# A change to a kernel

A Trainium2 kernel in raw Bass. Each change is traced through the code before it is run; then its result is given, and at the end why.

## The inputs

From the reference program:

~~~python
kernel_name = 'mk_decoder_postln_d2_seqx_r8_653d2b'
~~~

The reference program's inputs, by name, type and shape:

~~~text
x: float32 [4, 256, 256]
ctx_512: float32 [4, 256, 64]
L0_attn_q_a_w: float32 [256, 192]
L0_attn_q_a_ln_w: float32 [192]
L0_attn_q_b_w: float32 [192, 6144]
L0_attn_kv_a_w: float32 [256, 128]
L0_attn_kv_a_ln_w: float32 [64]
L0_attn_kv_b_w: float32 [64, 8192]
L0_attn_o_w: float32 [4096, 256]
L0_xattn_Wq: float32 [64, 64]
L0_xattn_Wk: float32 [64, 64]
L0_xattn_gamma_raw: float32 []
L0_ffn_Wr: float32 [256, 7]
L0_ffn_br: float32 [7]
L0_ffn_gate_bias: float32 [7]
L0_ffn_Wup: float32 [7, 256, 256]
L0_ffn_bup: float32 [7, 256]
L0_ffn_Wgate: float32 [7, 256, 256]
L0_ffn_bgate: float32 [7, 256]
L0_ffn_Wdown: float32 [7, 256, 256]
L0_ffn_bdown: float32 [7, 256]
L0_ffn_Wsu: float32 [256, 256]
L0_ffn_bsu: float32 [256]
L0_ffn_Wsg: float32 [256, 256]
L0_ffn_bsg: float32 [256]
L0_ffn_Wsd: float32 [256, 256]
L0_ffn_bsd: float32 [256]
L1_attn_Wqkv: float32 [256, 768]
L1_attn_bqkv: float32 [768]
L1_attn_Wout: float32 [256, 256]
L1_attn_bout: float32 [256]
L1_xattn_W_k: float32 [64, 64]
L1_xattn_b_k: float32 [64]
L1_xattn_ln_gamma: float32 [256]
L1_xattn_ln_beta: float32 [256]
L1_ffn_w_gate: float32 [1024, 256]
L1_ffn_w_up: float32 [1024, 256]
L1_ffn_w_down: float32 [256, 1024]
~~~

## The kernel

This version passes the check below. Parts that the changes do not touch are left out, as marked.

~~~python
from collections import defaultdict, deque
from contextlib import ExitStack
from dataclasses import dataclass
import numpy as np
import concourse.bass as bass
from concourse import mybir
F32 = mybir.dt.float32
F32R = mybir.dt.float32r
U32 = mybir.dt.uint32
I32 = mybir.dt.int32
ALU = mybir.AluOpType
ACT = mybir.ActivationFunctionType
AX = mybir.AxisListType.X
P = 128
B, S, D = 4, 256, 256
T = B * S
NT = T // P
TB = S // P
DC = D // P
HALF = 512
NHALF = T // HALF
TH = HALF // P
CTX = 64
NH, QLR, KVLR, DR, DN, DV = 32, 192, 64, 64, 128, 128
QREST = QLR - P
# ... lines 26 to 33 left out
NE = E_ROUTED + 1
# ... lines 35 to 48 left out
HT = HID // P
MT = 2
# ... lines 51 to 62 left out
def plain(ap):
    return ap.bitcast(F32)
class Signal:
    def __init__(self, sem, keys):
        self.sem = sem
# ... lines 68 to 72 left out
        self.sem, self.n = sem, 0
# ... lines 74 to 83 left out
    def wait_ge(self, sem, value):
        if self.seen.get(id(sem), 0) < value:
            self.engine.wait_ge(sem, value)
            self.seen[id(sem)] = value
class Turns:
    def __init__(self):
        self.place, self.before, self.latest = {}, {}, {}
    def take(self, turn, place):
        self.place[turn], self.before[turn] = place, self.latest.get(place)
# ... lines 93 to 112 left out
    def stage(self, step, parts, *needs, holds=(), ahead=0.0, items=1):
        self.parts[step], self.ahead[step], self.items[step] = [], ahead, items
        for part in parts.split(","):
            engine, us = part.split()
            engine, _, table = engine.partition(":")
            self.parts[step].append((engine, float(us), table))
        self.needs[step] = [n if isinstance(n, By) else By(n, self.LAST) for n in needs]
        self.holds[step] = list(holds)
    LAST = "last"
    def levels(self):
        after = defaultdict(list)
# ... lines 124 to 222 left out
    before = unit_readers(n - 2)
    return before[i] if unit_parts(n) == 3 else sorted(set(sum(before, [])))
def make_plan():
# ... lines 226 to 229 left out
    stage = plan.stage
# ... lines 231 to 263 left out
        before = [] if g < 2 else [s for part in unit_readers(g - 2) for s in part]
# ... lines 265 to 333 left out
    for e in range(NE):
        for h in range(NHALF):
# ... lines 336 to 339 left out
            stage(("e_gate", e, h), "PE 2.79, ACT:silu 1.35, POOL 2.7", ("e_u", e, h), ("split", U_EXPERT + e, 1),
                  holds=[bank("e_gate", e, h, j, left=(("e_gate", e, h), "ACT")) for j in range(DC)]
                  + [Hold("probs", ("e_gate", e, h, j), By(("e_split", e, h), "DVE")) for j in range(DC)], items=2)
# ... lines 343 to 348 left out
    for h in range(NHALF):
        stage(("exp_stats", h), "DVE 2.7, POOL 2.4", *[("e_down", e, h) for e in range(NE)],
              holds=[stat(("exp_stats", h), ("exp_norm", h))])
# ... lines 352 to 357 stand in the diff
        for i in range(TB):
            stage(("qkv", b, i), "PE 1.68, DVE 1.27, POOL 1.35", ("xT", "attn1", b), ("split", U_QKV, 0), ("consts",),
                  holds=[bank("qk", b, i, left=(("qkv", b, i), "DVE")), Hold("rope1", (b, i), By(("qkv", b, i), "POOL")),
                         Hold("probs", ("qk", b, i), By(("qk_split", b, i), "POOL"))])
            stage(("qk_split", b, i), "ACT 1.1, POOL 1.45", ("qkv", b, i), ("rows1",),
                  *[By(("qkT", b - 1, g), "PE") for g in range(G1) if b], items=2)
        stage(("v1", b), "PE 1.7, ACT 0.6", ("xT", "attn1", b), ("split", U_QKV, 0), ("consts",), ("rows1",),
              *[By(("pv1", b - 2, g), "PE") for g in range(G1) if b >= 2],
# ... lines 366 to 378 stand in the diff
                      *[By(("st1", b, g, p - 1) if p else ("st1", b - (g == 0), (g - 1) % G1, GH // 2 - 1), "PE")] if b or p or g else [],
                      holds=[bank("st1", b, h, left=(("st1", b, g, p), "ACT")) for h in pair]
                      + [Hold("probs", ("st1", b, h), By(("pv1", b, g), "PE")) for h in pair], items=2)
            stage(("top_split", b, g), "ACT 0.2, DVE 0.2", *[("s1", b, g, p) for p in range(GH // 2)])
            stage(("top_T", b, g), "PE 0.15, ACT 0.28, SP 2.3, WAY 2", ("top_split", b, g),
# ... lines 384 to 430 left out
ORDER = PLAN.order
# ... lines 432 to 434 left out
def write_program(nc, ctx, a, out_dram):
    def room(side="left"):
        stack = ctx.enter_context(ExitStack())
        def sb(name, shape, dt=F32):
            return stack.enter_context(nc.sbuf_tensor(name, shape, dt, side=side))
        return stack, sb
    def several(sb, name, n, shape, dt=F32):
# ... lines 442 to 447 left out
    _, sb = room()
    ident = sb("identity", [P, P])
# ... lines 450 to 458 left out
    probs = several(sb, "probs", N_PROBS, [P, 2 * S])
    soft = several(sb, "soft", 14, [P, 3, 2])
    RAW, SPLIT = GH * (2 * P + 2 * KVLR + D) + 2 * GH * DR, 3 * DC * D
    w_raw = several(sb, "w_raw", 2, [P, RAW])
# ... lines 463 to 475 left out
    power = sb("power", [P, TH])
    bn = several(sb, "bn", 5, [P, TH, 8])
    bias1 = sb("bias1", [P, 4 * D], F32R)
# ... lines 479 to 485 stand in the diff
    key_tok = sb("key_tok", [P, NT, KVLR + DR])
    ctx_pair = pairs(sb, "ctx_pair", 2, [P, 2, S])
    adjacency = sb("adjacency", [P, NT, D])
# ... lines 489 to 492 left out
    keyT = several(sb0, "keyT", 2, [P, T])
    qk_x = sb0("qk_x", [CTX, 2, T])
# ... lines 495 to 500 left out
    start, sb = room()
    low = sb("low", [P, NT, Q0 + QLR + QREST])
# ... lines 503 to 511 left out
    moe, sb = room("right")
# ... lines 513 to 515 left out
    _, sb = room()
# ... lines 517 to 519 left out
    top_tok = several(sb, "top_tok", 3, [P, TB, GH])
    top_rows = several(sb, "top_rows", 3, [P, TB, 2, GH], F32R)
    topT = several(sb, "topT", 3, [2 * GH, S], F32R)
    qT1, kT1 = [sb("qT1_0", [P, GH, S], F32R)], [sb("kT1_0", [P, GH // 2, S], F32R)]
    moe.close()
    for n in range(1, N_QK1):
        qT1.append(sb(f"qT1_{n}", [P, GH, S], F32R))
        kT1.append(sb(f"kT1_{n}", [P, GH // 2, S], F32R))
    _, sb = room("right")
# ... lines 529 to 533 left out
    bi_stat = several(sb, "bi_stat", 2, [P, 3, TB])
    outT = several(sb, "outT", 2, [CTX, S])
    g1_pair = pairs(sb, "g1_pair", 2, [P, HALF])
    for rows in (q_rows, k_rows):
# ... lines 538 to 545 stand in the diff
    rope_turns, qT_turns, ctx_turns, u_turns, g_turns, g1_turns, qk1_turns, top1_turns, rope1_turns, ctx1_turns = (
        PLAN.turns[r] for r in ("rope", "qT", "ctx", "u_pair", "g_pair", "g1", "qk1", "top1", "rope1", "ctx1"))
    names = []
    def signal(name, keys):
        names.append(name)
        return Signal(ctx.enter_context(nc.semaphore(name)), list(keys))
# ... lines 552 to 563 left out
        return signal.sem, max(signal.at[k] for k in keys)
# ... lines 565 to 588 left out
    scored1 = signal("scored1", heads1(keys, "s1"))
# ... lines 590 to 626 left out
    consts_hi = signal("consts_hi", [0])
# ... lines 628 to 630 left out
    top_hi = signal("top_hi", keys("top_split"))
# ... lines 632 to 669 left out
    consts_lo = signal("consts_lo", [0])
    qk_turned = signal("qk_turned", keys("qkv"))
    kT1_copied = signal("kT1_copied", keys("qkT"))
    top1 = signal("top1", heads1(keys, "s1"))
    top_lo = signal("top_lo", keys("top_split"))
# ... lines 675 to 689 left out
    zeroed = signal("zeroed", [s[0] for s in ORDER["POOL"] if s[0] in ("zero", "rows1", "late_rows1")])
    gated = signal("gated", keys("e_gate", range(DC)))
    qk_roped = signal("qk_roped", keys("qkv"))
    qk_lo = signal("qk_lo", keys("qk_split", "qk"))
    split_lo = signal("split_lo", keys("split"))
    own_dve, own_pool = (ctx.enter_context(nc.semaphore(n)) for n in ("own_dve", "own_pool"))
    names += ["own_dve", "own_pool"]
    def dma_semaphore(name):
# ... lines 698 to 710 stand in the diff
        place = top1_turns.place[b, g]
        rank = [k for k in keys_in_order_of("SP")("top_T") if top1_turns.place[k] == place].index((b, g))
        return top_landed_at[place], 16 * 2 * HEADS_PER_TILE * (rank + 1)
    def q_swapped(n, g, p):
        place = qT_turns.place[n, g, p]
        rank = [k for k in keys_in_order_of("SP")("q") if qT_turns.place[k] == place].index((n, g, p))
        return q_swapped_at[place], 16 * len(SWAPS) * (rank + 1)
    def qT_free(n, g, p):
        before = qT_turns.before[n, g, p]
# ... lines 720 to 806 left out
    def bank_of(turn):
        return bank[banks.place[turn]]
    def bank_free(turn):
        before = banks.before[turn]
        return [] if before is None else [bank_left(before)]
    def probs_free(turn):
        before = in_probs.before[turn]
# ... lines 814 to 822 left out
        before = in_probsT.before[turn]
# ... lines 824 to 827 left out
        before = qk1_turns.before[b, g]
        return [] if before is None else [latest(st1_ready, [(before[0], GH * before[1] + h) for h in range(GH)])]
    def soft_free(turn):
        before = in_soft.before[turn]
# ... lines 832 to 849 left out
        before = turns.before[turn]
        return [] if before is None else [signal[before + tail]]
    def diagonal(t):
        return t[:, :].rearrange("p (i s) -> p i s", s=P)[:, 0::2 * TB - 1, :]
# ... lines 854 to 860 stand in the diff
            return t.matmul(out, lhsT, rhs, start=start, stop=stop, skip_group_check=shared)
        def mm3(out, lhsT, rhs, start=True, stop=True, shared=False):
            mm(out, lhsT.hi, rhs.hi, start, False, shared)
            mm(out, lhsT.hi, rhs.lo, False, False, shared)
            return mm(out, lhsT.lo, rhs.hi, False, stop, shared)
# ... lines 866 to 869 left out
        def transpose(out, in_):
            rows = in_.shape[0]
            return t.transpose(out, in_, ident[0:rows, 0:rows])
# ... lines 873 to 876 left out
        for step in ORDER["PE"]:
            name, *k = step
            if name == "down":
                h, = k
                for tile in tiles_of[h]:
                    out = wait_bank(("low", tile))[:, 0:Q0 + QLR]
# ... lines 883 to 885 left out
                            mm(bank_of(("low", tile))[:, :], ones1[:, :], bias1[:, 0:2 * D])
                    w.wait_ge(*landed(f"xT{min(tile // TB, 2)}"))
                    w.wait_ge(*landed("low"))
                    mm(out, xT[:, 0, tile * P:(tile + 1) * P], w_down0[:, 0, :], True, False)
                    mm(out, xT[:, 1, tile * P:(tile + 1) * P], w_down0[:, 1, :], False, True).then_inc(low_ready.sem, 1)
            elif name == "down_T":
                h, = k
                w.wait_ge(*landed("identity"))
# ... lines 894 to 924 left out
            elif name == "q":
# ... lines 926 to 933 left out
                for kind in (1, 0):
                    out = wait_bank(("q", n, g, p, ("lat", "rot")[kind]))[:, :]
                    first, rest = (w_q[:, c, kind, 2 * p:2 * p + 2, :] for c in range(2))
                    mm3(out, first, qaT[:, 0, at], True, False)
                    mm(out, rest.hi, qaT.hi[:, 1, at], False, False)
                    mm(out, rest.hi, qaT.lo[:, 1, at], False, True).then_inc(q_ready.sem, 1)
            elif name == "s":
# ... lines 941 to 947 left out
                for j in range(2):
# ... lines 949 to 951 left out
                    mm(out[:, S:S + P], q[:, j, at:at + P], keys_b[:, 0:P]).then_inc(scored.sem, 1)
# ... lines 953 to 961 left out
            elif name == "pv":
# ... lines 963 to 966 left out
                for h in range(GH):
# ... lines 968 to 971 left out
                    mm(out[:, P:S], key_tok[:, t1, 0:KVLR], p[:, S:S + P], False, True, True).then_inc(pv_ready.sem, 1)
# ... lines 973 to 989 left out
            elif name == "adj_sim":
# ... lines 991 to 993 left out
                for i, tile in enumerate(batch_tiles(b)):
                    out = wait_bank(("adj_sim", b, i))[:, 0:S]
                    mm(out, qk_x[:, 0, tile * P:(tile + 1) * P], qk_x[:, 1, cols(b)]).then_inc(sim_ready.sem, 1)
# ... lines 997 to 1005 left out
            elif name == "ctx_tok":
                w.wait_ge(*landed("xattn"))
                w.wait_ge(*landed("ctx"))
# ... lines 1009 to 1012 left out
            elif name == "ctx_T":
                for h in range(NHALF):
                    out = wait_bank(("ctx_T", h))[0:CTX, :]
                    mm(out, w_kv_x[:, :], ctxT[:, h * HALF:(h + 1) * HALF]).then_inc(ctx_T_ready.sem, 1)
# ... lines 1017 to 1025 left out
            elif name == "route_lin":
                h, = k
                w.wait_ge(*split_lo["router", 0])
# ... lines 1029 to 1065 left out
            elif name == "e_down":
# ... lines 1067 to 1069 left out
                outs = []
                if e == E_ROUTED:
                    w.wait_ge(*route_T_copied[h,])
                    w.wait_ge(*landed("router"))
                    for i in range(TH):
                        if i % 2 == 0:
                            outs.append(wait_bank(("e_down", e, h, i // 2)))
# ... lines 1077 to 1079 left out
                for i in range(TH // 2):
                    out = outs[i] if outs else wait_bank(("e_down", e, h, i))
# ... lines 1082 to 1086 left out
            elif name == "qkv":
# ... lines 1088 to 1090 left out
                w.wait_ge(*xT_lo["attn1", b])
                w.wait_ge(*consts_lo[0])
# ... lines 1093 to 1097 left out
            elif name == "v1":
# ... lines 1099 to 1101 left out
                w.wait_ge(*xT_lo["attn1", b])
                w.wait_ge(*consts_lo[0])
                out = wait_bank(("v", b))
                for i, tile in enumerate(batch_tiles(b)):
                    part = out[:, i * D:(i + 1) * D]
                    mm(part, ones1[:, :], bias1[:, 2 * D:3 * D], i == 0, False, True)
                    for c in range(DC):
                        ins = mm3(part, xT_pair[:, c, tile * P:(tile + 1) * P], w_qkv[:, c, 2 * D:], False, c == DC - 1, True)
# ... lines 1110 to 1124 stand in the diff
                n = qk1_turns.place[b, g]
# ... lines 1126 to 1138 stand in the diff
                w.wait_ge(*top_lo[b, g])
                out = wait_bank(("top_T", b, g))
                for i in range(TB):
                    ins = transpose(out[0:2 * GH, i * P:(i + 1) * P],
                                    plain(top_rows[top1_turns.place[b, g]][:, i, :, :]).rearrange("p c h -> p (c h)"))
                ins.then_inc(topT_ready.sem, 1)
            elif name == "st1":
                b, g, p = k
                n = qk1_turns.place[b, g]
                outs = [wait_bank(("st1", b, GH * g + 2 * p + j)) for j in range(2)]
                w.wait_ge(*top_landed(b, g))
                for j, out in enumerate(outs):
# ... lines 1151 to 1157 stand in the diff
                w.wait_ge(*v_copied[b,])
                bank_pv = wait_bank(("pv1", b, g))
                for h in range(GH):
                    p = probs[in_probs.place["st1", b, g * GH + h]]
                    w.wait_ge(*exped1[b, g * GH + h])
                    for j in range(TB):
                        ins = mm(bank_pv[h * HS1:(h + 1) * HS1, 0:S],
# ... lines 1165 to 1182 left out
            elif name == "out1":
                b, = k
                w.wait_ge(*ctx1_T_copied[b,])
                w.wait_ge(*landed("attn1"))
                w.wait_ge(*consts_lo[0])
# ... lines 1188 to 1210 left out
            elif name == "f_up":
                h, m = k
                u, at, rows = h * (HT // MT) + m // MT, slice(h * HALF, (h + 1) * HALF), slice(m % MT * P, (m % MT + 1) * P)
# ... lines 1214 to 1247 left out
    def scalar_program(s):
        w = Waits(s)
        def copy(out, in_, **kw):
            return s.activation(out, in_, ACT.Copy, **kw)
# ... lines 1252 to 1260 left out
        for step in ORDER["ACT"]:
            name, *k = step
            if name == "down":
                h, = k
                for tile in tiles_of[h][::2]:
                    src = bank_of(("low", tile))
                    w.wait_ge(*low_ready[tile])
                    copy(low[:, tile, 0:Q0 + QLR], src[:, 0:Q0 + QLR]).then_inc(low_even.sem, 1)
                    for i, (lo_, hi_) in enumerate(LOW_PARTS):
# ... lines 1270 to 1272 left out
                        ins = s.activation(square_even[tile // 2 % 2][:, lo_:hi_], src[:, lo_:hi_], ACT.Square,
                                           scale=float(hi_ - lo_) ** -0.5, accum_out=sums[:, h, i, at:at + 1])
                    ins.then_inc(low_squared.sem, 1)
            elif name == "down_scale":
# ... lines 1277 to 1279 left out
                for i, tile in enumerate(tiles_of[h]):
                    w.wait_ge(*q_twice[tile])
                    q = low[:, tile, Q0:Q0 + QLR]
                    copy(q, q, scale=r[:, i:i + 1]).then_inc(q_scaled.sem, 1)
            elif name == "down_T":
                h, = k
                at = slice(h * HALF, (h + 1) * HALF)
                w.wait_ge(*landed("const"))
                for c in range(2):
                    w.wait_ge(*lowT_ready[h, c])
                    copy(qaT.hi[:, c, at], bank_of(("qaT", h, c))[:, :], scale=q_ln[:, c:c + 1]).then_inc(lowT_hi.sem, 1)
                w.wait_ge(*lowT_ready[h, "key"])
                copy(keyT[0][:, at], bank_of(("keyT", h))[:, :]).then_inc(lowT_hi.sem, 1)
            elif name == "consts":
                bias_in = y[:, 0:4, :].rearrange("p t d -> p (t d)")
                w.wait_ge(*landed("attn1"))
# ... lines 1296 to 1302 stand in the diff
            elif name == "w_q":
                g, = k
                _, _, rot, _, _ = group_raw(g)
# ... lines 1306 to 1309 left out
                copy(w_q.hi[:, :, 1, :, :], rot).then_inc(rot_hi.sem, 1)
                w.wait_ge(*absorbed[g,])
                out = bank_of(("absorb", g))[:, :].rearrange("p (c h d) -> p c h d", c=2, h=GH)
                copy(w_q.hi[:, :, 0, :, :], out).then_inc(abs_hi.sem, 1)
            elif name == "w_v":
# ... lines 1315 to 1318 left out
                copy(group_out(g).hi, bank_of(("vo", g))[:, :].rearrange("p (j n) -> p j n", n=D)).then_inc(vo_hi.sem, 1)
            elif name == "q_lat":
# ... lines 1321 to 1325 left out
                for j in range(2):
                    rows = turned_rows(j)[1]
                    ins = copy(dst[rows, j, :], src[rows, :])
                ins.then_inc(q_lat.sem, 1)
            elif name == "s":
                b, g, half = k
                for h in (2 * half, 2 * half + 1):
                    p, st = probs[in_probs.place["s", b, g, h]], soft[in_soft.place[b, g, h]]
                    for r, (at, _) in enumerate(SCORES0):
                        w.wait_ge(*top[b, g, h, r])
                        ins = s.activation(p[:, at], p[:, at], ACT.Exp, bias=st[:, 0, r:r + 1], scale=-1.0,
                                           accum_out=st[:, 1, r:r + 1])
# ... lines 1338 to 1353 left out
            elif name == "adj_gate":
                w.wait_ge(*landed("xattn"))
                s.activation(gate_col[:, 1:2], gate_col[:, 0:1], ACT.Exp, scale=-1.0).then_inc(gate_exp.sem, 1)
# ... lines 1357 to 1362 left out
            elif name == "adj_sim":
                b, = k
                for i in range(TB):
# ... lines 1366 to 1368 left out
                    copy(sim_buf[i][:, 0, :], bank_of(("adj_sim", b, i))[:, 0:S]).then_inc(sim_copied.sem, 1)
                    w.wait_ge(*sim_copied[b, i])
                    s.activation(sim_buf[i][:, 2, :], sim_buf[i][:, 0, :], ACT.Exp, scale=-1.0 / 16).then_inc(sim_exp.sem, 1)
# ... lines 1372 to 1384 left out
            elif name == "split":
                unit, i = k
                if unit == "router":
                    w.wait_ge(*landed("router"))
                    copy(w_router.hi[:, :, :], w_router_in[:, :, :]).then_inc(split_hi.sem, 1)
                else:
# ... lines 1391 to 1394 left out
                    copy(dst.hi, src).then_inc(split_hi.sem, 1)
            elif name == "route_lin":
                h, = k
                w.wait_ge(*route_ready[step])
                copy(gate_T[h][:, :], bank_of(step)[0:NE, :]).then_inc(route_copied.sem, 1)
# ... lines 1400 to 1424 left out
            elif name == "e_split":
                e, h = k
                gp = g_pair[g_turns.place[e, h]]
                for j in range(DC):
# ... lines 1429 to 1431 left out
                    copy(gp.hi[:, j, :], probs[in_probs.place["e_gate", e, h, j]][:, :]).then_inc(e_g_hi.sem, 1)
            elif name == "qk_split":
# ... lines 1434 to 1436 left out
                w.wait_ge(*zeroed["rows1"])
                for part, rows in enumerate((q_rows, k_rows)):
                    if b:
                        w.wait_ge(*latest(qkT_ready, [(b - 1, g, "qk"[part]) for g in range(G1)]))
                    copy(rows[:, i, :, part * HD1:(part + 2) * HD1].rearrange("p h (a d) -> p h a d", a=2),
                         qk[:, part, :, :].unsqueeze(2).to_broadcast([P, H1, 2, HD1])).then_inc(qk_hi.sem, 1)
            elif name == "v1":
                b, = k
                w.wait_ge(*v_ready[b,])
                w.wait_ge(*zeroed["rows1"])
# ... lines 1447 to 1452 left out
            elif name == "qkT":
# ... lines 1454 to 1456 left out
                if b or g:
                    w.wait_ge(*zeroed["late_rows1"])
                for left in qk1_free(b, g):
                    w.wait_ge(*left)
                for j in range(2):
                    ins = copy(dst[head_rows(j), j::2, :], src[head_rows(j), :].rearrange("p (t s) -> p t s", s=S))
                ins.then_inc(qT1_copied.sem, 1)
            elif name == "top_split":
                b, g = k
                n = top1_turns.place[b, g]
# ... lines 1467 to 1473 stand in the diff
                if top1_turns.before[b, g] is not None:
                    w.wait_ge(*top_landed(*top1_turns.before[b, g]))
                copy(topT[top1_turns.place[b, g]][:, :], bank_of(("top_T", b, g))[0:2 * GH, 0:S]).then_inc(topT_copied.sem, 1)
            elif name == "st1":
                b, g, p = k
                for h in range(GH * g + 2 * p, GH * g + 2 * p + 2):
# ... lines 1480 to 1482 left out
                    s.activation(probs[in_probs.place["st1", b, h]][:, :], bank_of(("st1", b, h))[:, :], ACT.Exp,
                                 scale=SCALE1).then_inc(exped1.sem, 1)
            elif name == "pv1":
                b, g = k
                w.wait_ge(*zeroed["late_rows1"])
# ... lines 1488 to 1490 left out
                copy(ctx1[ctx1_turns.place[b, g]][:, :], bank_of(("pv1", b, g))[:, 0:S]).then_inc(ctx1_copied.sem, 1)
# ... lines 1492 to 1513 left out
            elif name == "bi_kv":
# ... lines 1515 to 1518 left out
                copy(outT[b % 2][:, :], bank_of(("bi_kv", b))[0:CTX, 0:S]).then_inc(bi_kv_copied.sem, 1)
            elif name == "sim_max":
# ... lines 1521 to 1523 left out
                for i in range(TB):
                    ins = s.activation(bi[b % 2][:, i, :], bi[b % 2][:, i, :], ACT.Exp, bias=st[:, 0, i:i + 1],
                                       accum_out=st[:, 1, i:i + 1])
# ... lines 1527 to 1534 left out
            elif name == "f_split":
# ... lines 1536 to 1539 left out
                copy(g1_pair[g1_turns.place[h, m]].hi[:, :], probs[in_probs.place["f_up", h, m]][:, :]).then_inc(f_g_hi.sem, 1)
    def vector_program(v):
        w, own = Waits(v), Own(own_dve)
        def ts(out, in0, s1, s2, op0, op1=None):
# ... lines 1544 to 1546 left out
        def tt(out, in0, in1, op):
            return v.tensor_tensor(out, in0, in1, op)
        def stt(out, in0, s, in1, op0, op1):
            return v.scalar_tensor_tensor(out=out, in0=in0, scalar=s, in1=in1, op0=op0, op1=op1)
# ... lines 1551 to 1567 left out
        def statistics(step, tiles, eps=LN_EPS):
# ... lines 1569 to 1583 left out
            if step in seeded.at:
                ts(ve, variance, eps, None, ALU.add).then_inc(seeded.sem, 1)
# ... lines 1586 to 1590 left out
        def two(t):
            return t[:, :].rearrange("p (t d) -> p t d", d=D)
        rows_of_sim, mixed, summed_by = {}, {}, {}
        for step in ORDER["DVE"]:
# ... lines 1595 to 1600 left out
                                  bank_of(("low", tile))[:, 0:Q0 + QLR]).then_inc(low_odd.sem, 1)
# ... lines 1602 to 1668 left out
            elif name == "s":
                b, g, half = k
                for h in (2 * half, 2 * half + 1):
# ... lines 1672 to 1675 left out
                    for r, (at, mask) in enumerate(SCORES0):
                        v.tensor_tensor_reduce(out=p[:, at], in0=bank_of(("s", b, g, h))[:, at], in1=mask, scale=-SCALE0,
                                               scalar=3.0e38, op0=ALU.add, op1=ALU.min,
                                               accum_out=st[:, 0, r:r + 1]).then_inc(top.sem, 1)
# ... lines 1680 to 1741 left out
            elif name == "xT":
                tag, b = k
                if tag != "bilinear":
                    w.wait_ge(*xT_hi[tag, b])
                    tt(xT_pair.lo[:, :, cols(b)], bank_of(("xT", tag, b))[:, :].rearrange("p (c s) -> p c s", s=S),
                       plain(xT_pair.hi[:, :, cols(b)]), ALU.subtract).then_inc(xT_lo.sem, 1)
# ... lines 1748 to 1760 left out
            elif name == "route_gate":
# ... lines 1762 to 1764 left out
                rows = [router_rows[:, j, :].unsqueeze(1).to_broadcast([P, TH, NE]) for j in range(2)]
                w.wait_ge(*route_ready[step])
                w.wait_ge(*landed("router"))
                tt(gate, bank_of(step)[:, 0:TH * NE].rearrange("p (t e) -> p t e", e=NE), rows[0],
                   ALU.add).then_inc(route_added.sem, 1)
# ... lines 1770 to 1786 left out
                tt(pick, pick, other, ALU.add).then_inc(route_picked.sem, 1)
            elif name == "route_soft":
# ... lines 1789 to 1798 left out
                tt(tmp, tmp, st[:, :, 2:3].to_broadcast([P, TH, NE]), ALU.subtract).then_inc(route_shifted.sem, 1)
# ... lines 1800 to 1814 left out
            elif name == "e_u":
                e, h = k
                up = u_pair[u_turns.place[e, h]]
                for i in range(DC):
                    w.wait_ge(*e_u_copied[e, h, i])
                    tt(up.lo[:, i, :], probs[in_probs.place["e_u", e, h, i]][:, :], plain(up.hi[:, i, :]),
                       ALU.subtract).then_inc(e_u_lo.sem, 1)
            elif name == "e_split":
                e, h = k
                gp = g_pair[g_turns.place[e, h]]
                for j in range(DC):
                    w.wait_ge(*e_g_hi[e, h, j])
                    tt(gp.lo[:, j, :], probs[in_probs.place["e_gate", e, h, j]][:, :], plain(gp.hi[:, j, :]),
                       ALU.subtract).then_inc(e_g_lo.sem, 1)
            elif name == "e_down":
                e, h = k
                for i in range(TH):
# ... lines 1832 to 1835 left out
                    stt(y[:, t, :], bank_of(("e_down", e, h, i // 2))[:, i % 2 * D:(i % 2 + 1) * D], probs_e[:, t, e:e + 1],
                        (y if h in summed_by else x)[:, t, :], ALU.mult, ALU.add).then_inc(e_added.sem, 1)
# ... lines 1838 to 1842 left out
            elif name == "qkv":
# ... lines 1844 to 1848 left out
                w.wait_ge(*landed("attn1"))
# ... lines 1850 to 1854 left out
                tt(r1[:, :, hd:HD1], qk[:, :, 0:hd], sin[1], ALU.mult).then_inc(qk_turned.sem, 1)
            elif name == "qkT":
                b, g = k
                w.wait_ge(*qkT_ready[b, g, "k"])
                if b or g:
                    w.wait_ge(*zeroed["late_rows1"])
                for left in qk1_free(b, g):
                    w.wait_ge(*left)
                v.tensor_copy(kT1[qk1_turns.place[b, g]][:, :, :], bank_of(("qkT", b, g, "k"))[:, :].rearrange(
                    "p (t s) -> p t s", s=S)).then_inc(kT1_copied.sem, 1)
            elif name == "s1":
                b, g, p = k
# ... lines 1867 to 1883 stand in the diff
                inv = ctx1_inv[:, :].rearrange("p (i h) -> p i h", i=TB)
                w.wait_ge(*ctx1_back_ready[b, g])
                for other in ctx1_before(b, g):
# ... lines 1887 to 1892 left out
                tt(dst, out[:, :, :, 0:HD1], inv.unsqueeze(3).to_broadcast([P, TB, GH, HD1]), ALU.mult).then_inc(ctx1_normed.sem, 1)
            elif name == "out1":
# ... lines 1895 to 1897 left out
                tt(batch_rows(y, b), two(bank_of(("out1", b))), batch_rows(x, b), ALU.add).then_inc(y1_added.sem, 1)
# ... lines 1899 to 1902 left out
            elif name == "sim_stats":
                b, = k
                w.wait_ge(*bi_sim_ready[b,])
                w.wait_ge(*landed("attn1"))
                scores = two(bank_of(("bi_sim", b)))
# ... lines 1908 to 1912 left out
            elif name == "sim_max":
# ... lines 1914 to 1920 left out
                v.reduce_max(st[:, 0, :], bi[b % 2][:, :, :], AX, negate=True).then_inc(bi_max.sem, 1)
# ... lines 1922 to 1931 left out
            elif name == "f_up":
# ... lines 1933 to 1936 left out
                tt(sl[:, :], bank_of(("f_up", h, m, 1))[:, :], sl[:, :], ALU.mult).then_inc(f_mult.sem, 1)
            elif name == "f_split":
# ... lines 1939 to 1941 left out
                tt(gp.lo[:, :], probs[in_probs.place["f_up", h, m]][:, :], plain(gp.hi[:, :]), ALU.subtract).then_inc(f_g_lo.sem, 1)
            elif name == "out_stats":
# ... lines 1944 to 1946 left out
                tt(batch_rows(y, b), two(bank_of(("f_down", b // 2, b % 2))), batch_rows(x, b), ALU.add).then_inc(y2_added.sem, 1)
                w.wait_ge(*y2_added[b,])
                statistics(step, [y[:, t, :] for t in batch_tiles(b)])
            elif name == "out_norm":
# ... lines 1951 to 1953 left out
                for i, t in enumerate(batch_tiles(b)):
                    ts(x[:, t, :], y[:, t, :], bn[place][:, i, 6:7], stat[place][:, 1, i:i + 1], ALU.subtract,
                       ALU.mult).then_inc(out_normed.sem, 1)
    def pool_program(g_):
# ... lines 1958 to 1960 left out
        def tt(out, in0, in1, op):
            return g_.tensor_tensor(out, in0, in1, op)
        def reciprocal_root(step):
            place, n = in_stat.place[step], len(tiles_of[0]) if step[0] == "exp_stats" else TB
            ve, r, s_ = (stat[place][:, j, 0:n] for j in range(3))
            w.wait_ge(*zeroed["zero"])
# ... lines 1967 to 2003 left out
        for next_step in ORDER["POOL"]:
# ... lines 2005 to 2039 left out
            elif name == "w_q":
# ... lines 2041 to 2044 left out
                tt(w_q.lo[:, 0, 1, :, :], rot[:, 0, :, :], plain(w_q.hi[:, 0, 1, :, :]), ALU.subtract).then_inc(rot_lo.sem, 1)
            elif name == "q":
# ... lines 2047 to 2050 left out
                for j in range(2):
                    rows = turned_rows(j)[0]
# ... lines 2053 to 2062 left out
            elif name == "split":
                unit, i = k
                w.wait_ge(*split_hi[unit, i])
                if unit == "router":
                    tt(w_router.lo[:, :, :], w_router_in[:, :, :], plain(w_router.hi[:, :, :]), ALU.subtract).then_inc(split_lo.sem, 1)
                else:
# ... lines 2069 to 2071 left out
                    tt(dst.lo, src, plain(dst.hi), ALU.subtract).then_inc(split_lo.sem, 1)
            elif name == "e_gate":
                e, h = k
                for j in range(DC):
# ... lines 2076 to 2078 left out
                    tt(sl[:, :], sl[:, :], u[:, :], ALU.mult).then_inc(gated.sem, 1)
            elif name == "rows1":
# ... lines 2081 to 2091 left out
                g_.memset(plain(k_rows[:, 1, :, LATE1:END1]), 1.0).then_inc(zeroed.sem, 1)
            elif name == "late_rows1":
# ... lines 2094 to 2096 left out
                ins.then_inc(zeroed.sem, 1)
            elif name == "qkv":
# ... lines 2099 to 2103 left out
                tt(qk[:, :], rope_tmp1[0][:, :], rope_tmp1[1][:, :], ALU.add).then_inc(qk_roped.sem, 1)
            elif name == "qk_split":
                b, i = k
                qk = probs[in_probs.place["qk", b, i]][:, :].rearrange("p (c h d) -> p c h d", c=2, d=HD1)
                for part, (rows, lo, hi) in enumerate(((q_rows, 2 * HD1, 0), (k_rows, 0, HD1))):
# ... lines 2109 to 2111 left out
                    tt(rows[:, i, :, lo:lo + HD1], qk[:, part, :, :], plain(rows[:, i, :, hi:hi + HD1]),
                       ALU.subtract).then_inc(qk_lo.sem, 1)
            if step in seeded.at:
                reciprocal_root(step)
    def sync_program(q):
        w = Waits(q)
        def load(name, pairs):
            for dst, src in pairs:
                q.dma_start(dst, src).then_inc(loaded[name], 16)
        def load_unit(n):
# ... lines 2122 to 2139 left out
            elif n == U_QKV:
                q.dma_start(qkv_view(w_raw[n % 2]), a["L1_attn_Wqkv"].rearrange("(c p) n -> p c n", p=P)).then_inc(part_a, 16)
# ... lines 2142 to 2148 left out
        small = {
            **{f"xT{i}": [(xT[:, :, at], a["xT"].rearrange("(c p) t -> p c t", p=P)[:, :, at])]
               for i, at in enumerate((cols(0), cols(1), slice(HALF, T)))},
            "low": [(w_down0[:, :, Q0:], a["L0_attn_q_a_w"].rearrange("(c p) n -> p c n", p=P)),
                    (w_down0[:, :, 0:Q0], a["L0_attn_kv_a_w"].rearrange("(c p) n -> p c n", p=P))],
            "const": [(mask0[:, :], a["mask0"]), (rope0[:, :, :, :], a["rope0"]), (rope0_T[:, :, :], a["rope0_T"]), (q_ln[:, :], a["q_ln"]),
                      (kv_ln[:, :], a["L0_attn_kv_a_ln_w"].partition_broadcast(P))],
            "identity": [(ident[:, :], a["identity"])],
            "x": [(x[:, :, :], a["x"].rearrange("b (t p) d -> p (b t) d", p=P))],
            "ctx": [(ctxT[:, :], a["ctxT"])],
            "xattn": [(w_qk_x[:, 0, :], a["L0_xattn_WqT"]), (w_qk_x[:, 1, :], a["L0_xattn_WkT"]),
                      (gate_col[:, 0:1], a["gamma_raw"].partition_broadcast(P)),
                      (w_kv_x[:, :], a["L1_xattn_WkT"]), (kv_bias_col[:, :], a["L1_b_col"]),
# ... lines 2162 to 2171 stand in the diff
                       (iota[:, :], a["iota"]),
                       (b_down[0:E_ROUTED, :], a["L0_ffn_bdown"]), (b_down[E_ROUTED:NE, :], a["bsd_row"]),
                       (b_up[:, 0:E_ROUTED, :], a["bup_cols"]), (b_up[:, E_ROUTED, :], a["bsu_cols"]),
                       (b_gate[:, 0:E_ROUTED, :], a["bgate_cols"]), (b_gate[:, E_ROUTED, :], a["bsg_cols"])],
        }
        for name, *k in ORDER["SP"]:
            if name == "load":
                n, = k
# ... lines 2180 to 2185 stand in the diff
                        for read in (absorbed, vo_ready, rot_lo, rot_rest):
                            w.wait_ge(*read[n - 2,])
                    elif n >= 2:
# ... lines 2189 to 2206 left out
            elif name == "top_T":
# ... lines 2208 to 2210 left out
                for c in range(2):
                    for j in range(HEADS_PER_TILE):
                        row = HK1 * j + MAX1 + c
                        q.dma_start(plain(qT1[n][row:row + 1, j::2, :]),
                                    plain(topT[place][c * GH + j:(c + 1) * GH:2, :])).then_inc(top_landed_at[place], 16)
# ... lines 2216 to 2228 left out
def rope_table(n, dim):
    inv = (1.0 / np.float32(10000.0) ** (np.arange(0, dim, 2, dtype=np.float32) / np.float32(dim))).astype(np.float32)
    angle = np.arange(n, dtype=np.float32)[:, None] * inv
    cos, sin = np.cos(angle).astype(np.float32), np.sin(angle).astype(np.float32)
    return np.stack([np.concatenate([cos, cos], 1), np.concatenate([-sin, sin], 1)], 1)
def constants():
# ... lines 2235 to 2248 stand in the diff
        "iota": np.broadcast_to(np.arange(NE, dtype=np.float32), (P, NE)).copy(),
    }
def layouts(w):
    q_b = w["L0_attn_q_b_w"].reshape(QLR, NH, DQK)
    kv_b = w["L0_attn_kv_b_w"].reshape(KVLR, NH, DN + DV)
    out = {
        "x": w["x"],
        "xT": w["x"].reshape(T, D).T,
        "ctxT": w["ctx_512"].reshape(T, CTX).T,
        "w_nopeT": np.concatenate([q_b, q_b[P:]])[:, :, :DN].transpose(2, 1, 0),
# ... lines 2259 to 2262 left out
        "q_ln": np.stack([w["L0_attn_q_a_ln_w"][0:P], np.tile(w["L0_attn_q_a_ln_w"][P:QLR], 2)], 1),
# ... lines 2264 to 2296 left out
~~~

## The check

Each version is built for the chip and then run in the instruction-level simulator with its race detector on. The run must end, and the outputs must be finite and agree with the reference within bounds. A version can fail by a data race, a semaphore race, a deadlock, NaN or inf, wrong values, a read of memory that it has not written, or a refusal by the build. The simulator fills memory that was never written with NaN and refuses most reads of bytes that still belong to an earlier tile.

## Change 1, to the kernel above

~~~diff
--- before.py
+++ after.py
@@ -352,6 +352,7 @@
         stage(("exp_norm", h), "ACT 1.7", ("exp_stats", h))
     every_expert = [("e_down", e, h) for e in range(NE) for h in range(NHALF)]
     stage(("late_rows1",), "POOL 4", *every_expert)
+    stage(("load", "mask1"), "SP 0.5, DMA 0.6, WAY 2", ("rows1",))
     stage(("rows1",), "POOL 4", *[("att_mix", b) for b in range(B)], *[("e_u", 0, h) for h in range(NHALF)])
     for b in range(B):
         transposed("attn1", b, "DVE", ("exp_norm", b // 2))
@@ -366,13 +367,13 @@
               holds=[bank("v", b, left=(("v1", b), "ACT"))])
         for g in range(G1):
             heads = range(GH * g, GH * g + GH)
-            stage(("qkT", b, g), "PE 0.5, ACT 1.2, DVE 0.6", ("qk_split", b, 0), ("qk_split", b, 1), ("consts",),
+            stage(("qkT", b, g), "PE 0.87, ACT 1.2, DVE 0.6", ("qk_split", b, 0), ("qk_split", b, 1), ("load", "identity"),
                   *[("late_rows1",)] if b or g else [],
                   holds=[bank("qkT", b, g, "q", left=(("qkT", b, g), "ACT")), bank("qkT", b, g, "k", left=(("qkT", b, g), "DVE")),
                          Hold("qk1", (b, g), By(("st1", b, g, GH // 2 - 1), "PE"), None if b or g else (0,))])
             for p in range(GH // 2):
                 pair = (GH * g + 2 * p, GH * g + 2 * p + 1)
-                stage(("s1", b, g, p), "PE 0.79, DVE 1.2", ("qkT", b, g), ("consts",),
+                stage(("s1", b, g, p), "PE 0.5, DVE 1.7", ("qkT", b, g), ("load", "mask1"),
                       holds=[bank("s1", b, h, left=(("s1", b, g, p), "DVE")) for h in pair]
                       + ([Hold("top1", (b, g), By(("top_T", b, g), "SP"))] if p == 0 else []), items=2)
                 stage(("st1", b, g, p), "PE 0.79, ACT:exp 1.0", ("top_T", b, g),
@@ -479,7 +480,7 @@
     ones1 = sb("ones1", [P, P], F32R)
     w_out1 = sb("w_out1", [P, DC, D])
     ln_rows = sb("ln_rows", [P, 2, S])
-    mask1 = sb("mask1", [P, 2, P], F32R)
+    mask1 = sb("mask1", [P, P], F32R)
     ident1 = sb("ident1", [P, P], F32R)
     rope1 = sb("rope1", [P, TB, 2, HD1])
     heads0, sb = room()
@@ -538,8 +539,9 @@
         rows = rows[:, :, :, :].rearrange("p i h d -> p (i h d)")
         g1_pair += [Pair(*(rows[:, (2 * i + j) * HALF:(2 * i + j + 1) * HALF] for j in range(2))) for i in range(2)]
     rope_buf = [xT[:, i, :].rearrange("p (k t) -> p k t", k=2) for i in range(DC)] + [rope_buf2]
-    mask1_in = probs[6][:, 0:2 * P].rearrange("p (i s) -> p i s", i=2)
+    mask1_in = probs[6][:, 0:P]
     probs_eT, gate_T = ([xT[0:NE, i, j * HALF:(j + 1) * HALF] for i in range(NHALF)] for j in range(2))
+    mask1_rows = w_raw[0][:, SPLIT:SPLIT + TB * S].rearrange("p (i s) -> p i s", s=S)
     square_even, square_odd = probs[0:2], probs[2:4]
     rope_tmp = [probs[4 + h][:, :].rearrange("p (i t d) -> p i t d", i=2, d=DR) for h in range(NHALF)]
     banks, in_probs, in_probsT, in_soft, in_stat = (PLAN.turns[r] for r in ("bank", "probs", "probsT", "soft", "stat"))
@@ -698,13 +700,13 @@
         names.append(name)
         return ctx.enter_context(nc.semaphore(name))
     loaded = {n: dma_semaphore(f"loaded_{n}") for n in
-              ("xT0", "xT1", "xT2", "low", "const", "identity", "x", "ctx", "xattn", "attn1", "router")}
+              ("xT0", "xT1", "xT2", "low", "const", "identity", "x", "ctx", "xattn", "attn1", "router", "mask1")}
     raw_loaded = [[dma_semaphore(f"raw{i}_{part}") for part in "ab"] for i in range(2)]
     key_swapped = [dma_semaphore(f"key_swapped{h}") for h in range(NHALF)]
     q_swapped_at = [dma_semaphore(f"q_swapped{i}") for i in range(N_QT)]
     top_landed_at = [dma_semaphore(f"top_landed{i}") for i in range(3)]
     stored = [dma_semaphore(f"stored{b}") for b in range(B)]
-    N_LOADS = {"xT0": 1, "xT1": 1, "xT2": 1, "low": 2, "const": 5, "identity": 1, "x": 1, "ctx": 1, "xattn": 6, "attn1": 9, "router": 10}
+    N_LOADS = {"xT0": 1, "xT1": 1, "xT2": 1, "low": 2, "const": 5, "identity": 1, "x": 1, "ctx": 1, "xattn": 6, "attn1": 9, "mask1": 1, "router": 10}
     def landed(name):
         return loaded[name], 16 * N_LOADS[name]
     def top_landed(b, g):
@@ -854,7 +856,7 @@
     def head_rows(j):
         return slice(HK1 * j, HK1 * (j + 1))
     def rows_of_head(t):
-        return t[:, :, :, :].rearrange("p i h d -> p i (h d)")
+        return plain(t[:, :, :, :]).rearrange("p i h d -> p i (h d)")
     def tensor_program(t):
         w = Waits(t)
         def mm(out, lhsT, rhs, start=True, stop=True, shared=False):
@@ -1110,15 +1112,13 @@
                 ins.then_inc(v_ready.sem, 1)
             elif name == "qkT":
                 b, g = k
-                w.wait_ge(*consts_hi[0])
                 for part, rows in (("q", q_rows), ("k", k_rows)):
                     out = wait_bank(("qkT", b, g, part))
                     for i in range(TB):
                         w.wait_ge(*qk_lo[b, i, part])
                         for t_ in range(GH // 2):
                             first = (GH * g + 2 * t_) * HK1
-                            ins = t.transpose(out[:, t_ * S + i * P:t_ * S + (i + 1) * P].bitcast(F32R),
-                                              rows_of_head(rows)[:, i, first:first + P], ident1[:, :])
+                            ins = transpose(out[:, t_ * S + i * P:t_ * S + (i + 1) * P], rows_of_head(rows)[:, i, first:first + P])
                     ins.then_inc(qkT_ready.sem, 1)
             elif name == "s1":
                 b, g, p = k
@@ -1126,13 +1126,11 @@
                 outs = [wait_bank(("s1", b, GH * g + 2 * p + j)) for j in range(2)]
                 w.wait_ge(*qT1_copied[b, g])
                 w.wait_ge(*kT1_copied[b, g])
-                w.wait_ge(*consts_lo[0])
                 for j, out in enumerate(outs):
                     for i in range(TB):
-                        mm(out[:, i * S:(i + 1) * S], qT1[n][:, 2 * p + j, i * P:(i + 1) * P], kT1[n][:, p, :], i == 0, False, True)
-                for out in outs:
-                    mm(diagonal(out), ident1[:, :], mask1[:, 0, :].unsqueeze(1).to_broadcast([P, TB, P]),
-                       False, True, True).then_inc(scored1.sem, 1)
+                        ins = mm(out[:, i * S:(i + 1) * S], qT1[n][:, 2 * p + j, i * P:(i + 1) * P], kT1[n][:, p, :],
+                                 i == 0, i == TB - 1, True)
+                    ins.then_inc(scored1.sem, 1)
             elif name == "top_T":
                 b, g = k
                 w.wait_ge(*top_hi[b, g])
@@ -1151,7 +1149,7 @@
                     for i in range(TB):
                         mm(out[:, i * S:(i + 1) * S], kT1[n][:, p, i * P:(i + 1) * P], qT1[n][:, 2 * p + j, :], i == 0, False, True)
                 for out in outs:
-                    mm(diagonal(out), ident1[:, :], mask1[:, 1, :].unsqueeze(1).to_broadcast([P, TB, P]),
+                    mm(diagonal(out), ident1[:, :], mask1[:, :].unsqueeze(1).to_broadcast([P, TB, P]),
                        False, True, True).then_inc(st1_ready.sem, 1)
             elif name == "pv1":
                 b, g = k
@@ -1296,7 +1294,7 @@
                 w.wait_ge(*landed("identity"))
                 w.wait_ge(*zeroed["zero"])
                 copy(ident1[:, :], ident[:, :])
-                copy(mask1[:, :, :], mask1_in[:, :, :])
+                copy(mask1[:, :], mask1_in)
                 for row in BIAS_ROWS:
                     ins = copy(bias1[row:row + 1, :], bias_in[row:row + 1, :])
                 ins.then_inc(consts_hi.sem, 1)
@@ -1467,7 +1465,7 @@
                 w.wait_ge(*latest(top1, [(b, GH * g + h) for h in range(GH)]))
                 for left in free(top1_turns, (b, g), topT_ready):
                     w.wait_ge(*left)
-                copy(top_rows[n][:, :, 0, :], top_tok[n][:, :, :], scale=-1.0).then_inc(top_hi.sem, 1)
+                copy(top_rows[n][:, :, 0, :], top_tok[n][:, :, :]).then_inc(top_hi.sem, 1)
             elif name == "top_T":
                 b, g = k
                 w.wait_ge(*topT_ready[b, g])
@@ -1867,17 +1865,24 @@
                 for j in range(2):
                     h = GH * g + 2 * p + j
                     w.wait_ge(*scored1[b, h])
+                    w.wait_ge(*landed("mask1"))
                     for turns in (top_hi, top_lo):
                         for left in free(top1_turns, (b, g), turns):
                             w.wait_ge(*left)
-                    v.reduce_max(top_tok[top1_turns.place[b, g]][:, :, 2 * p + j], two(bank_of(("s1", b, h))), AX).then_inc(top1.sem, 1)
+                    tops = top_tok[top1_turns.place[b, g]]
+                    for i in range(TB):
+                        scores = bank_of(("s1", b, h))[:, i * S:(i + 1) * S]
+                        ins = v.tensor_tensor_reduce(
+                            out=scores, in0=scores, in1=mask1_rows[:, i, :], scale=-1.0, scalar=3.0e38, op0=ALU.add,
+                            op1=ALU.min, accum_out=tops[:, i, 2 * p + j:2 * p + j + 1])
+                    ins.then_inc(top1.sem, 1)
             elif name == "top_split":
                 b, g = k
                 n = top1_turns.place[b, g]
                 w.wait_ge(*latest(top1, [(b, GH * g + h) for h in range(GH)]))
                 w.wait_ge(*top_hi[b, g])
-                stt(top_rows[n][:, :, 1, :], top_tok[n][:, :, :], -1.0, plain(top_rows[n][:, :, 0, :]), ALU.mult,
-                    ALU.subtract).then_inc(top_lo.sem, 1)
+                tt(top_rows[n][:, :, 1, :], top_tok[n][:, :, :], plain(top_rows[n][:, :, 0, :]),
+                   ALU.subtract).then_inc(top_lo.sem, 1)
             elif name == "ctx1_back":
                 b, g = k
                 out = bank_of(("ctx1_back", b, g))[:, 0:TB * P].rearrange("p (i h d) -> p i h d", i=TB, h=GH)
@@ -2162,10 +2167,11 @@
                       (kv_bias_row[:, :], a["L1_xattn_b_k"].partition_broadcast(P))],
             "attn1": [(y[row:row + 1, lo_:hi_, :], a[name].rearrange("(o t d) -> o t d", o=1, d=D))
                       for row in BIAS_ROWS for name, lo_, hi_ in (("L1_attn_bqkv", 0, 3), ("L1_attn_bout", 3, 4))]
-            + [(mask1_in[:, :, :], a["mask1"]), (rope1[:, :, :, :], a["rope1"]),
+            + [(mask1_in, a["mask1"]), (rope1[:, :, :, :], a["rope1"]),
                (w_out1[:, :, :], a["L1_attn_Wout"].rearrange("(c p) n -> p c n", p=P)),
                (ln_rows[:, 0, :], a["L1_xattn_ln_gamma"].partition_broadcast(P)),
                (ln_rows[:, 1, :], a["L1_xattn_ln_beta"].partition_broadcast(P))],
+            "mask1": [(mask1_rows[:, :, :], a["mask1_rows"])],
             "router": [(w_router_in[:, :, 0:E_ROUTED], a["L0_ffn_Wr"].rearrange("(c p) n -> p c n", p=P)),
                        (router_rows[:, 0, 0:E_ROUTED], a["L0_ffn_br"].partition_broadcast(P)),
                        (router_rows[:, 1, 0:E_ROUTED], a["L0_ffn_gate_bias"].partition_broadcast(P)),
@@ -2180,6 +2186,8 @@
                 if n in small:
                     if n == "router":
                         w.wait_ge(*zeroed["zero"])
+                    if n == "mask1":
+                        w.wait_ge(*zeroed["rows1"])
                     load(n, small[n])
                 else:
                     if n >= 2 and n - 2 < U_EXPERT:
@@ -2235,14 +2243,17 @@
     q, k = np.arange(P)[:, None], np.arange(S)[None, :]
     mask0 = np.where(k - P > q, np.float32(NEG), np.float32(0))
     mask1 = np.where(np.arange(P)[None, :] > q, np.float32(MASKED1), np.float32(0))
-    mask1 = np.stack([mask1, mask1.T], 1)
+    mask1_rows = np.zeros((P, TB, S), np.float32)
+    for i in range(TB):
+        mask1_rows[:, i, i * P:(i + 1) * P] = mask1
     def by_tile(t):
         return np.ascontiguousarray(t.reshape(TB, P, *t.shape[1:]).swapaxes(0, 1))
     cos, sin = rope_table(S, DR).swapaxes(0, 1)
     return {
         "identity": np.eye(P, dtype=np.float32),
         "mask0": mask0.astype(np.float32),
-        "mask1": mask1.astype(np.float32),
+        "mask1": mask1.T.astype(np.float32),
+        "mask1_rows": mask1_rows,
         "rope0": by_tile(rope_table(S, DR)),
         "rope0_T": np.tile(np.stack([cos, -sin], 0).transpose(2, 0, 1), (2, 1, 1)),
         "rope1": by_tile(rope_table(S, HD1)),
~~~

### Trace

1. Hunks in order.
 - Plan: new `("load","mask1")` after `rows1`; `qkT` needs `load identity`; `s1` needs `load mask1`; costs change.
 - `mask1` shrinks to [P,P].
 - `mask1_in` becomes `probs[6][:, 0:P]`; `mask1_rows` is a view of `w_raw[0][:, SPLIT:SPLIT+TB*S]`.
 - New semaphore `loaded_mask1`, count 1.
 - `rows_of_head` bitcasts to F32.
 - PE `qkT`: fp32 transpose through `ident`, `consts_hi` wait removed.
 - PE `s1`: mask matmul and `consts_lo` wait removed, `scored1` on the last score matmul.
 - PE `st1`: single-plane `mask1`.
 - ACT: `mask1` copy; `top_rows` hi without scale -1.
 - DVE `s1`: two `tensor_tensor_reduce` per head, in place in PSUM; `top_split` becomes a subtract.
 - SP: DMA for `mask1_rows` after `zeroed["rows1"]`.
 - Host constants: transposed `mask1`, new `mask1_rows`.

2. Plan. `load mask1` is declared before `rows1`. Could a forward reference fail? `st1` already names `("top_T", b, g)`, which is declared after it, so forward needs are accepted. The edges run att_mix/e_u -> rows1 -> load mask1 -> s1, and rows1 needs nothing from s1. No cycle appears. The planner body is left out; it may shift the order, but it receives the new edges.

3. Shapes of the new view. SPLIT = 3*2*256 = 1536 floats, and TB*S = 512, so the view ends at 2048. RAW = GH*(256+128+256)+2*GH*64 = 768*GH. `HS1`-style quarter tiles and the `"p (c h d)"` absorb bank (2*GH*KVLR = 512) give GH = 4, so RAW = 3072. The view is in bounds. DMA source [128,2,256] equals destination [128,2,256].

4. Who else uses those bytes? Layer-0 group units fill all of RAW. NH/GH = 8 groups are units 0..7, with even units in `w_raw[0]`. The last is unit 6. The first expert unit in slot 0 is unit 8, and SP loads it only after `for read in (absorbed, vo_ready, rot_lo, rot_rest): w.wait_ge(*read[n - 2,])`, that is, after the readers of unit 6. `rows1` needs `e_u 0` for both halves, whose weights come from the first expert unit, and SP waits for `zeroed["rows1"]` before the mask DMA. The WAR and WAW against group 6 are therefore ordered.

5. Can a later unit overwrite the mask? The qkv load takes DC*3*D = 1536 floats, exactly SPLIT. An expert has three DC*D matrices by the same size. The feed-forward load lines are left out, but their split destination is named by SPLIT as well. Nothing printed reaches column 1536 after layer 0.

6. SP count. `small["mask1"]` has one pair, one increment of 16; `landed("mask1")` = 16. `attn1` keeps two loads per bias row plus five, the same as before; 9 still holds. DVE waits for the full 16 before the first read.

7. PE `qkT`. `transpose(out, in_)` uses `ident[0:128, 0:128]` in fp32, with `in_` F32 through `plain` and an F32 bank out: dtypes agree. Output is 128 columns at `t_*S + i*P`; for t_=0,1 and i=0,1 the offsets are 0,128,256,384 in one bank. Each may clear bits, but nothing accumulates. The copies to `qT1` and `kT1` still write F32R tiles. Is `ident` landed for PE? `down_T` on PE does `w.wait_ge(*landed("identity"))` long before.

8. Removed waits. `st1` still reads `ident1` and `mask1`, written by ACT before the `consts_hi` increment. Which wait now covers PE? `qkv` on PE executes `w.wait_ge(*consts_lo[0])`, and `qkv` comes before `qk_split`, which comes before `qkT` and `st1`. `Waits.seen` made the removed `s1` wait on that same value redundant already. The DVE body that raises `consts_lo` is left out, but its low half must follow the high copies. `v1` rests on the same wait for `bias1`.

9. PE `s1`. Head bank: i=0 writes columns 0:256 with start True and clears the bank bits; i=1 writes 256:512 with start False onto clear bits, so it overwrites. This is the shared-bank idiom of the Trainium skill's PSUM page. The i=0 matmul never has stop. Does that matter? The page says `last_mm` has no observable effect on hardware; here the matmuls pass `skip_group_check` as True, and `st1` blocks 1 and 2 never receive a stop of their own either, because its diagonal matmul touches only blocks 0 and 3. `scored1` fires on i=1, and matmuls complete in order. One increment per head keeps the counts.

10. Mask placement. `diagonal` takes blocks 0::3, i.e. i=0 columns 0:128 and i=1 columns 128:256. `mask1_rows[:, i, i*P:(i+1)*P]` matches. Is the block i=0, keys 128:256 unmasked now? It received no diagonal mask before either; the `LATE1:END1` row columns handle it inside the matmul, and those are unchanged. `st1` formerly used plane 1, `mask1.T`; that is now the only plane.

11. DVE operands. `in0` and `out` are [128,256] fp32 in PSUM, `in1` is SBUF, `accum_out` is [128,1] in SBUF. One PSUM tensor input and a 4-byte PSUM write are legal. The layer-0 `s` step uses the same operation with one PSUM input. In place, each element maps to itself, so no shifted overlap arises.

12. DVE ordering. The i=0 and i=1 instructions touch disjoint PSUM columns and disjoint `tops` columns, so no dependency exists between them. Only i=1 increments `top1`. The queue is strict FIFO, and the instruction is one of two on one engine. `top_split` on ACT and DVE waits `latest(top1, ...)`. `top1` stays one increment per head (2 per `s1` step). The next bank owner waits for the DVE leaving signal after the in-place write. Does the old tile in `top_tok` still have readers? `free(top1_turns, ...)` for both `top_hi` and `top_lo` closes it.

13. Signs. The reduce gives min over -(s+mask), i.e. -max; layer 0 uses such a value directly as an Exp bias with `scale=-1.0`. Before: hi = round(-max), lo = -max - hi. After: `top_tok` = -max, hi = copy, lo = `top_tok - hi`. Identical. 3.0e38 as the seed is never kept, because every row has an unmasked key.

14. ACT `consts`: `copy(mask1[:, :], mask1_in)` is [128,128] on both sides, after `landed("attn1")`. The DMA brings `a["mask1"]` at [128,128].

15. Semaphore total and SBUF: one more semaphore, with the total not formable from what is printed; SBUF shrinks by 512 bytes per partition.

16. Weighing. No printed line yields a fault. The riskiest new access is the mask DMA into the upper part of `w_raw[0]`, closed by `w.wait_ge(*zeroed["rows1"])` together with the unit-6 reader waits before unit 8. The second is `ident1`/`mask1` in `st1`, closed by the `consts_lo` wait in `qkv`. Residual risk lies in hidden users of the `w_raw` tail and in the reordered plan. The forecast is a pass.

Verdict before the run: it passes the check (chance of passing: 83 in 100).

### Result

The version passed the check.

## Why change 1 passed

A near version failed with a data race:

~~~text
RaceCondition: Single-core race (core 0)
WRITE(w_raw1) without proper synchronization with prior op WRITE(w_raw1) which is DVE instruction #1304, but this WRITE is only synchronized with DVE instructions through #1302.
[cut]
~~~

From that version to this one:

~~~diff
--- before.py
+++ after.py
@@ -543,5 +543,4 @@
     probs_eT, gate_T = ([xT[0:NE, i, j * HALF:(j + 1) * HALF] for i in range(NHALF)] for j in range(2))
     mask1_rows = w_raw[0][:, SPLIT:SPLIT + TB * S].rearrange("p (i s) -> p i s", s=S)
-    masked1 = w_raw[1][:, SPLIT:SPLIT + S]
     square_even, square_odd = probs[0:2], probs[2:4]
     rope_tmp = [probs[4 + h][:, :].rearrange("p (i t d) -> p i t d", i=2, d=DR) for h in range(NHALF)]
@@ -1873,7 +1872,8 @@
                     tops = top_tok[top1_turns.place[b, g]]
                     for i in range(TB):
+                        scores = bank_of(("s1", b, h))[:, i * S:(i + 1) * S]
                         ins = v.tensor_tensor_reduce(
-                            out=masked1, in0=bank_of(("s1", b, h))[:, i * S:(i + 1) * S], in1=mask1_rows[:, i, :], scale=-1.0,
-                            scalar=3.0e38, op0=ALU.add, op1=ALU.min, accum_out=tops[:, i, 2 * p + j:2 * p + j + 1])
+                            out=scores, in0=scores, in1=mask1_rows[:, i, :], scale=-1.0, scalar=3.0e38, op0=ALU.add,
+                            op1=ALU.min, accum_out=tops[:, i, 2 * p + j:2 * p + j + 1])
                     ins.then_inc(top1.sem, 1)
             elif name == "top_split":
~~~

The place that could most easily have broken is the full-size result that `tensor_tensor_reduce` must write although only `accum_out` is wanted. The step issues four of these per `s1` step (two heads, two `i`), with an increment only on the second of each head. None waits for the one before it: the only wait on a DVE signal, `free(top1_turns, (b, g), top_lo)`, concerns an earlier `top_split`.

In the near version all of them wrote one scratch, `masked1 = w_raw[1][:, SPLIT:SPLIT + S]`. The message reports a WRITE of `w_raw1` whose prior WRITE is DVE instruction #1304, while the later one is synchronized only through #1302. The later write is likely the next `tensor_tensor_reduce`; the message does not name it. The deciding rule is the message's: after a DVE write, a second write of the same bytes needs a synchronization that covers the first, and, if the later write is indeed DVE's own, queue order on DVE does not count as one.

Here `scores = bank_of(("s1", b, h))[:, i * S:(i + 1) * S]` is both `in0` and `out`. The writes for `i` = 0 and 1 take columns 0:256 and 256:512, and each head has its own bank turn. PE fills the bank before `w.wait_ge(*scored1[b, h])` passes, and `bank_free` makes the bank's next user wait for DVE's `top1`. The accumulator columns `tops[:, i, 2 * p + j:2 * p + j + 1]` are disjoint too.

The trace in hindsight. The forecast was right. Step 12 decided it: disjoint PSUM columns, disjoint `tops` columns, and a next owner that waits for DVE; step 11 adds that each element maps to itself. It did not single out the place of the full-size result as the risk, and ranked the mask DMA first. Steps 3 to 5 take the value of `GH`, the unit numbers and the use of the `w_raw` tail from partly left-out lines; step 8 assumes that `consts_lo` follows the high copies; step 10 leans on unprinted row contents. The pass settles for the simulator that these accesses are ordered and that the unit-6 reasoning hides no race. It settles nothing about the chip, where this version is not run.

To carry over. When a reduction with `accum_out` is issued several times without waits between, check where its unwanted full-size output goes: one shared scratch needs ordering between the writes, while separate slices that a semaphore already hands over do not.
